# A change to a kernel

A Trainium2 kernel in Tile. Each change is traced through the code before it is run; then its result is given, and at the end why.

## The inputs

From the reference program:

~~~python
kernel_name = 'mk_flamingo_gated_d1_seqx_r2_4d1db9'
~~~

The reference program's inputs, by name, type and shape:

~~~text
x: float32 [8, 512, 512]
ctx_1024: float32 [8, 512, 512]
g_xattn: float32 [1]
g_ffn: float32 [1]
L0_xattn_Wq: float32 [512, 512]
L0_xattn_bq: float32 [512]
L0_xattn_Wk: float32 [512, 512]
L0_xattn_bk: float32 [512]
L0_xattn_Wv: float32 [512, 512]
L0_xattn_bv: float32 [512]
L0_xattn_Wo: float32 [512, 512]
L0_xattn_bo: float32 [512]
L0_ffn_Wr: float32 [512, 8]
L0_ffn_br: float32 [8]
L0_ffn_W1: float32 [8, 512, 2048]
L0_ffn_b1: float32 [8, 2048]
L0_ffn_W2: float32 [8, 2048, 512]
L0_ffn_b2: float32 [8, 512]
~~~

## The kernel

This version passes the check below.

~~~python
from contextlib import ExitStack
import concourse.bass as bass
import concourse.tile as tile
from concourse import mybir
from concourse.masks import make_identity, make_upper_triangular
from concourse._compat import with_exitstack
F32 = mybir.dt.float32
I32 = mybir.dt.int32
AF = mybir.ActivationFunctionType
ALU = mybir.AluOpType
AX = mybir.AxisListType
PSUM = bass.MemoryType.PSUM
DRAM = bass.MemoryType.DRAM
P = 128
B, S, D = 8, 512, 512
NH, HD = 16, 32
DC = D // P
TT = S // P
NT = B * TT
E, HID = 8, 2048
HC = HID // P
CAP = 615
CAPP = 624
HALF = CAPP // 2
ROWS = [P, P, P, P, CAPP - 4 * P]
NST = len(ROWS)
EPS = 1e-5
SCALE = 1.0 / float(HD) ** 0.5
TOP_BIT = 29
@with_exitstack
def gated_block(ctx: ExitStack, tc: tile.TileContext, a: dict, out: bass.AP):
    nc = tc.nc
    const = ctx.enter_context(tc.tile_pool(name="const", bufs=1))
    keep = ctx.enter_context(tc.tile_pool(name="keep", bufs=1))
    dram = ctx.enter_context(tc.tile_pool(name="dram", bufs=1, space=DRAM))
    ident = const.tile([P, P], F32, name="ident")
    make_identity(nc, ident)
    nhalf = const.tile([P, TT], F32, name="nhalf")
    nc.gpsimd.memset(nhalf, -0.5)
    def rows_of(ap, n, name):
        t = const.tile([P, n], F32, name=name)
        nc.sync.dma_start(out=t, in_=ap.partition_broadcast(P))
        return t
    xb = [keep.tile([P, TT, D], F32, name=f"xb{b}") for b in range(B)]
    logits = keep.tile([P, E, NT], F32, name="logits")
    xn_rows = dram.tile([B * S, D], F32, name="xn_rows")
    eo_rows = dram.tile([E * CAPP, D], F32, name="eo_rows")
    def load_x(b):
        nc.sync.dma_start(out=xb[b], in_=a["x"][b].rearrange("(j p) d -> p j d", p=P))
    load_x(0)
    tg_x = rows_of(a["g_xattn"], 1, "tg_x")
    nc.scalar.activation(tg_x, tg_x, AF.Tanh)
    tg_f = rows_of(a["g_ffn"], 1, "tg_f")
    nc.scalar.activation(tg_f, tg_f, AF.Tanh)
    br_b = rows_of(a["br"], E, "br_b")
    wr = const.tile([P, DC, E], F32, name="wr")
    nc.sync.dma_start(out=wr, in_=a["Wr"].rearrange("(c p) e -> p c e", p=P))
    def layer_norm(pool, src, dst_of):
        mv = pool.tile([P, TT, 2], F32, name="mv")
        for j in range(TT):
            st = pool.tile([P, 6], F32, name="bnst")
            nc.vector.bn_stats(st, src[:, j, :])
            nc.vector.bn_aggr(mv[:, j, :], st)
        rstd = pool.tile([P, TT], F32, name="rstd")
        nc.vector.tensor_scalar(rstd, mv[:, :, 1], EPS, None, ALU.add)
        nc.gpsimd.tensor_tensor(rstd, rstd, nhalf, ALU.pow)
        for j in range(TT):
            dst = dst_of(j)
            nc.vector.tensor_scalar(
                dst, src[:, j, :], mv[:, j, 0:1], rstd[:, j : j + 1], ALU.subtract, ALU.mult
            )
            yield j, dst
    with ExitStack() as at:
        wts = at.enter_context(tc.tile_pool(name="wts", bufs=1))
        acts = at.enter_context(tc.tile_pool(name="acts", bufs=1))
        probs = at.enter_context(tc.tile_pool(name="probs", bufs=2))
        small = at.enter_context(tc.tile_pool(name="small", bufs=4))
        ps_s = at.enter_context(tc.tile_pool(name="ps_s", bufs=2, space=PSUM))
        ps_t = at.enter_context(tc.tile_pool(name="ps_t", bufs=2, space=PSUM))
        ps_o = at.enter_context(tc.tile_pool(name="ps_o", bufs=2, space=PSUM))
        ctx_t, xn_t, q_t, k_t, v_s, o_t = {}, {}, {}, {}, {}, {}
        def load_ctx(b):
            ctx_t[b] = acts.tile([P, DC, S], F32, tag="ctx_t", name=f"ctx_t{b}")
            nc.sync.dma_start(out=ctx_t[b], in_=a["ctx_t"][b].rearrange("(c p) s -> p c s", p=P))
        w = {}
        def load_w(n):
            w[n] = wts.tile([P, DC, D], F32, name=f"w{n}")
            nc.sync.dma_start(out=w[n], in_=a[f"W{n}_t"].rearrange("(c p) o -> p c o", p=P))
        load_w("q")
        load_ctx(0)
        load_w("k")
        bq = wts.tile([P, DC], F32, name="bq")
        nc.sync.dma_start(out=bq, in_=a["bq_t"])
        bk = wts.tile([P, DC], F32, name="bk")
        nc.sync.dma_start(out=bk, in_=a["bk_t"])
        load_w("v")
        bv_b = wts.tile([P, D], F32, name="bv_b")
        nc.sync.dma_start(out=bv_b, in_=a["bv"].partition_broadcast(P))
        load_w("o")
        bo_b = wts.tile([P, D], F32, name="bo_b")
        nc.sync.dma_start(out=bo_b, in_=a["bo"].partition_broadcast(P))
        nc.vector.tensor_scalar(bo_b, bo_b, tg_x, None, ALU.mult)
        def transposed(src, dst):
            pt = ps_t.tile([P, DC, P], F32, tag="pt", name="pt")
            for c in range(DC):
                nc.tensor.transpose(pt[:, c, :], src[:, c * P : (c + 1) * P], ident)
            return pt, dst
        def ln1(b):
            xn_t[b] = acts.tile([P, DC, S], F32, tag="xn_t", name=f"xn_t{b}")
            def row(j):
                return probs.tile([P, D], F32, tag="xn", name="xn")
            for j, xn in layer_norm(small, xb[b], row):
                pt, dst = transposed(xn, xn_t[b][:, :, j * P : (j + 1) * P])
                nc.vector.tensor_copy(dst, pt)
        def qk(b):
            q_t[b] = acts.tile([P, DC, S], F32, tag="q_t", name=f"q_t{b}")
            k_t[b] = acts.tile([P, DC, S], F32, tag="k_t", name=f"k_t{b}")
            for c2 in range(DC // 2):
                for wt, src, dst, bias in ((w["q"], xn_t[b], q_t[b], bq), (w["k"], ctx_t[b], k_t[b], bk)):
                    ps = ps_s.tile([P, 2, S], F32, tag="ps", name="ps_qk")
                    for i in range(2):
                        c = 2 * c2 + i
                        for ic in range(DC):
                            nc.tensor.matmul(
                                ps[:, i, :],
                                lhsT=wt[:, ic, c * P : (c + 1) * P],
                                rhs=src[:, ic, :],
                                start=(ic == 0),
                                stop=(ic == DC - 1),
                            )
                        if i == 0:
                            nc.scalar.activation(dst[:, c, :], ps[:, i, :], AF.Identity, bias=bias[:, c : c + 1])
                        else:
                            nc.vector.tensor_scalar(dst[:, c, :], ps[:, i, :], bias[:, c : c + 1], None, ALU.add)
        def vv(b):
            v_s[b] = acts.tile([P, TT, D], F32, tag="v_s", name=f"v_s{b}")
            for j2 in range(TT // 2):
                ps = ps_s.tile([P, 2, S], F32, tag="ps", name="ps_v")
                for i in range(2):
                    j = 2 * j2 + i
                    for ic in range(DC):
                        nc.tensor.matmul(
                            ps[:, i, :],
                            lhsT=ctx_t[b][:, ic, j * P : (j + 1) * P],
                            rhs=w["v"][:, ic, :],
                            start=(ic == 0),
                            stop=(ic == DC - 1),
                        )
                    nc.vector.tensor_tensor(v_s[b][:, j, :], ps[:, i, :], bv_b, ALU.add)
        p_sb, p_t, po = {}, {}, {}
        def scores(u):
            b, hp, qc = u
            c, off = hp // 2, (hp % 2) * 64
            ps = ps_s.tile([P, 2, S], F32, tag="ps", name="ps_s")
            for i in range(2):
                r = slice(off + i * HD, off + (i + 1) * HD)
                nc.tensor.matmul(
                    ps[:, i, :],
                    lhsT=q_t[b][r, c, qc * P : (qc + 1) * P],
                    rhs=k_t[b][r, c, :],
                    start=True,
                    stop=True,
                )
            nm = small.tile([P, 2], F32, name="nm")
            nc.vector.tensor_reduce(nm, ps, AX.X, ALU.max)
            nc.vector.tensor_scalar(nm, nm, -SCALE, None, ALU.mult)
            pr = probs.tile([P, 2, S], F32, tag="pr", name="pr")
            rs = small.tile([P, 2], F32, name="rs")
            for i in range(2):
                nc.scalar.activation(
                    pr[:, i, :], ps[:, i, :], AF.Exp, bias=nm[:, i : i + 1], scale=SCALE, accum_out=rs[:, i : i + 1]
                )
            nc.vector.reciprocal(rs, rs)
            for i in range(2):
                nc.vector.tensor_scalar(pr[:, i, :], pr[:, i, :], rs[:, i : i + 1], None, ALU.mult)
            p_sb[u] = pr
        def transposes(u):
            b, hp, qc = u
            if qc == 0:
                p_t[b, hp] = [probs.tile([P, TT, S], F32, tag=f"p_t{i}", name=f"p_t{i}", bufs=1) for i in range(2)]
            pr = p_sb.pop(u)
            for i in range(2):
                pt, dst = transposed(pr[:, i, :], p_t[b, hp][i][:, :, qc * P : (qc + 1) * P])
                if i == 0:
                    nc.vector.tensor_copy(dst, pt)
                else:
                    nc.scalar.copy(dst, pt)
        def weighted(b, hp):
            c, off = hp // 2, (hp % 2) * 64
            if hp == 0:
                o_t[b] = acts.tile([P, DC, S], F32, tag="o_t", name=f"o_t{b}")
            if hp % 2 == 0:
                po[b] = ps_o.tile([P, S], F32, tag="po", name="po")
            pts = p_t.pop((b, hp))
            for i in range(2):
                h = 2 * hp + i
                for kc in range(TT):
                    nc.tensor.matmul(
                        po[b][off + i * HD : off + (i + 1) * HD, :],
                        lhsT=v_s[b][:, kc, h * HD : (h + 1) * HD],
                        rhs=pts[i][:, kc, :],
                        start=(kc == 0),
                        stop=(kc == TT - 1),
                    )
            if hp % 2 == 1:
                nc.vector.tensor_copy(o_t[b][:, c, :], po[b])
        def finish(b):
            for j2 in range(TT // 2):
                ps = ps_s.tile([P, 2, S], F32, tag="ps", name="ps_y")
                for i in range(2):
                    j = 2 * j2 + i
                    nc.gpsimd.tensor_tensor(xb[b][:, j, :], xb[b][:, j, :], bo_b, ALU.add)
                    for ic in range(DC):
                        nc.tensor.matmul(
                            ps[:, i, :],
                            lhsT=o_t[b][:, ic, j * P : (j + 1) * P],
                            rhs=w["o"][:, ic, :],
                            start=(ic == 0),
                            stop=(ic == DC - 1),
                        )
                    nc.vector.scalar_tensor_tensor(
                        xb[b][:, j, :], ps[:, i, :], tg_x, xb[b][:, j, :], ALU.mult, ALU.add
                    )
            def row(j):
                return probs.tile([P, D], F32, tag="xn", name="xn2")
            for j, xn in layer_norm(small, xb[b], row):
                t = b * TT + j
                nc.sync.dma_start(out=xn_rows[t * P : (t + 1) * P, :], in_=xn)
                xt = probs.tile([P, DC, P], F32, tag="xn2_t", name="xn2_t")
                pt, dst = transposed(xn, xt)
                nc.scalar.copy(dst, pt)
                pl = ps_t.tile([P, E], F32, tag="pt", name="pl")
                for c in range(DC):
                    nc.tensor.matmul(pl, lhsT=xt[:, c, :], rhs=wr[:, c, :], start=(c == 0), stop=(c == DC - 1))
                nc.vector.tensor_tensor(logits[:, :, t], pl, br_b, ALU.add)
        units = [(b, hp, qc) for b in range(B) for hp in range(NH // 2) for qc in range(TT)]
        ln1(0)
        qk(0)
        scores(units[0])
        vv(0)
        for n, u in enumerate(units):
            b, hp, qc = u
            if n + 1 < len(units):
                nxt = units[n + 1]
                if nxt[0] != b:
                    qk(b + 1)
                scores(nxt)
            if qc == 0 and n:
                prev = units[n - 1]
                weighted(prev[0], prev[1])
                if prev[0] != b:
                    vv(b)
                    finish(b - 1)
            transposes(u)
            if b + 1 < B and hp == 2 and qc == 0:
                load_x(b + 1)
                load_ctx(b + 1)
            if b + 1 < B and hp == 5 and qc == 0:
                ln1(b + 1)
        weighted(B - 1, NH // 2 - 1)
        finish(B - 1)
    rt = ctx.enter_context(tc.tile_pool(name="rt", bufs=1))
    wp = ctx.enter_context(tc.tile_pool(name="wp", bufs=3))
    hot = ctx.enter_context(tc.tile_pool(name="hot", bufs=2))
    ex = ctx.enter_context(tc.tile_pool(name="ex", bufs=2))
    ps_h = ctx.enter_context(tc.tile_pool(name="ps_h", bufs=3, space=PSUM))
    ps_a = ctx.enter_context(tc.tile_pool(name="ps_a", bufs=1, space=PSUM))
    full = [P, E, NT]
    def over_e(t):
        return t.unsqueeze(1).to_broadcast(full)
    def over_t(t):
        return t.unsqueeze(2).to_broadcast(full)
    def by_token(t):
        return t.rearrange("p e t -> p t e")
    def flat(t):
        return t.rearrange("p e t -> p (e t)")
    def rtile(name, shape=None, dt=F32):
        return rt.tile(full if shape is None else shape, dt, name=name)
    tt, stt, ts = nc.vector.tensor_tensor, nc.vector.scalar_tensor_tensor, nc.vector.tensor_scalar
    ones = rtile("ones", [P, P])
    nc.gpsimd.memset(ones, 1.0)
    before = rtile("before", [P, P])
    make_upper_triangular(nc, before, val=1.0, diag=False)
    e_m8 = rtile("e_m8")
    nc.gpsimd.iota(
        e_m8, [[1, E], [0, NT]], base=-E, channel_multiplier=0, allow_small_or_imprecise_dtypes=True
    )
    e_row = rtile("e_row")
    nc.gpsimd.iota(
        e_row, [[CAPP, E], [0, NT]], base=0, channel_multiplier=0, allow_small_or_imprecise_dtypes=True
    )
    tok = rtile("tok", [P, NT])
    nc.gpsimd.iota(tok, [[P, NT]], base=0, channel_multiplier=1, allow_small_or_imprecise_dtypes=True)
    lane = rtile("lane", [P, P])
    nc.gpsimd.iota(lane, [[1, P]], base=0, channel_multiplier=0, allow_small_or_imprecise_dtypes=True)
    tile_no = rtile("tile_no", [P, NST])
    nc.gpsimd.iota(tile_no, [[1, NST]], base=1, channel_multiplier=0, allow_small_or_imprecise_dtypes=True)
    carry = rtile("carry")
    nc.gpsimd.memset(carry, 1.0)
    nc.gpsimd.memset(carry[:, :, 0:1], 0.0)
    bits = rtile("bits", [P, TOP_BIT + 1], I32)
    for i in range(TOP_BIT + 1):
        nc.gpsimd.memset(bits[:, i : i + 1], 1 << i)
    b1 = rtile("b1", [P, E * HC])
    nc.sync.dma_start(out=b1, in_=a["b1_t"])
    mx = rtile("mx", [P, NT])
    nc.vector.tensor_reduce(mx, by_token(logits), AX.X, ALU.max)
    pr = rtile("pr_r")
    tt(pr, logits, over_e(mx), ALU.subtract)
    nc.scalar.activation(pr, pr, AF.Exp)
    sm = rtile("sm", [P, NT])
    nc.vector.tensor_reduce(sm, by_token(pr), AX.X, ALU.add)
    nc.vector.reciprocal(sm, sm)
    tt(pr, pr, over_e(sm), ALU.mult)
    def largest(p, k):
        m = rtile(f"m{k}", [P, NT])
        nc.vector.tensor_reduce(m, by_token(p), AX.X, ALU.max)
        oh = rtile(f"oh{k}")
        tt(oh, p, over_e(m), ALU.is_equal)
        stt(flat(oh), flat(oh), -float(E), flat(e_m8), ALU.mult, ALU.add)
        first = rtile(f"first{k}", [P, NT])
        nc.vector.tensor_reduce(first, by_token(oh), AX.X, ALU.min)
        ts(first, first, float(E), None, ALU.add)
        tt(oh, e_m8, over_e(first), ALU.is_equal)
        return m, oh
    m0, oh0 = largest(pr, 0)
    rest = rtile("rest")
    stt(flat(rest), flat(oh0), -2.0, flat(pr), ALU.mult, ALU.add)
    m1, oh1 = largest(rest, 1)
    gate = rtile("gate")
    chosen = rtile("chosen")
    tt(chosen, oh0, oh1, ALU.add)
    tt(gate, pr, chosen, ALU.mult)
    stt(flat(gate), flat(chosen), -1.0, flat(gate), ALU.add, ALU.add)
    hits = rtile("hits")
    def total(mask, name):
        part = rt.tile([P, E], F32, tag="part", name="part")
        nc.vector.tensor_reduce(part, mask, AX.X, ALU.add)
        ps = ps_h.tile([P, E], F32, tag="ph", name=name)
        nc.tensor.matmul(ps, lhsT=ones, rhs=part, start=True, stop=True)
        return ps
    thr = rtile("thr", [P, E], I32)
    nc.vector.memset(thr, 0)
    cand = rtile("cand", [P, E], I32)
    inc = rtile("inc", [P, E], I32)
    for i in range(TOP_BIT, -1, -1):
        tt(cand, thr, bits[:, i : i + 1].to_broadcast([P, E]), ALU.bitwise_or)
        tt(hits, gate, over_t(cand.bitcast(F32)), ALU.is_ge)
        cnt = total(hits, "cnt")
        ts(inc, cnt, float(CAP), float(1 << i), ALU.is_ge, ALU.mult)
        tt(thr, thr, inc, ALU.bitwise_or)
    def places(mask, dst):
        ps = ps_h.tile([P, 2, E * NT], F32, tag="ph", name="places")
        nc.tensor.matmul(ps[:, 0, :], lhsT=before, rhs=flat(mask), start=True, stop=True)
        nc.tensor.matmul(ps[:, 1, :], lhsT=ones, rhs=flat(mask), start=True, stop=True)
        tot = rt.tile([P, E * NT], F32, tag="tot", name="tot")
        nc.vector.tensor_copy(tot, ps[:, 1, :])
        run = rt.tile([P, E * NT], F32, tag="run", name="run")
        nc.vector.tensor_tensor_scan(run, flat(carry), tot, 0.0, ALU.mult, ALU.add)
        tt(run, run, tot, ALU.subtract)
        tt(flat(dst), ps[:, 0, :], run, ALU.add)
    sel = rtile("sel")
    ties = rtile("ties")
    pos = rtile("pos")
    need = rtile("need", [P, E])
    tt(sel, gate, over_t(thr.bitcast(F32)), ALU.is_gt)
    tt(ties, gate, over_t(thr.bitcast(F32)), ALU.is_equal)
    above = total(sel, "above")
    ts(need, above, -1.0, float(CAP), ALU.mult, ALU.add)
    places(ties, pos)
    tt(hits, pos, over_t(need), ALU.is_lt)
    tt(ties, ties, hits, ALU.mult)
    tt(sel, sel, ties, ALU.add)
    places(sel, pos)
    pos_i = rtile("pos_i", dt=I32)
    nc.vector.tensor_copy(pos_i, pos)
    lo_i = rtile("lo_i", dt=I32)
    ts(lo_i, pos_i, P - 1, None, ALU.bitwise_and)
    ts(pos_i, pos_i, 7, None, ALU.logical_shift_right)
    lo = rtile("lo")
    nc.vector.tensor_copy(lo, lo_i)
    hi = rtile("hi")
    nc.vector.tensor_copy(hi, pos_i)
    stt(flat(hi), flat(hi), 1.0, flat(sel), ALU.add, ALU.mult)
    slots = rtile("slots", [P, E, NST], I32)
    def slot_tokens(e):
        by_tile = hot.tile([P, NT, NST], F32, tag="by_tile", name="by_tile")
        tt(
            by_tile,
            hi[:, e, :].unsqueeze(2).to_broadcast([P, NT, NST]),
            tile_no.unsqueeze(1).to_broadcast([P, NT, NST]),
            ALU.is_equal,
        )
        tt(by_tile, by_tile, tok.unsqueeze(2).to_broadcast([P, NT, NST]), ALU.mult)
        ps = ps_h.tile([P, NST], F32, tag="ph", name="slot_ps")
        step = NT // 4
        for g in range(4):
            by_lane = hot.tile([P, step, P], F32, tag="by_lane", name="by_lane")
            tt(
                by_lane,
                lo[:, e, g * step : (g + 1) * step].unsqueeze(2).to_broadcast([P, step, P]),
                lane.unsqueeze(1).to_broadcast([P, step, P]),
                ALU.is_equal,
            )
            for j in range(step):
                t = g * step + j
                nc.tensor.matmul(
                    ps, lhsT=by_lane[:, j, :], rhs=by_tile[:, t, :], start=(t == 0), stop=(t == NT - 1)
                )
        nc.vector.tensor_copy(slots[:, e, :], ps)
    xg, xg_t = {}, {}
    def gather(e):
        slot_tokens(e)
        xg[e] = []
        for s, m in enumerate(ROWS):
            t = ex.tile([P, D], F32, tag="xg", name="xg", bufs=NST)
            nc.gpsimd.indirect_dma_start(
                out=t[:m, :],
                out_offset=None,
                in_=xn_rows[:, :],
                in_offset=bass.IndirectOffsetOnAxis(ap=slots[:m, e, s : s + 1], axis=0),
            )
            xg[e].append(t)
    def turn(e):
        xg_t[e] = ex.tile([P, DC, CAPP], F32, tag="xg_t", name="xg_t")
        for s, (t, m) in enumerate(zip(xg.pop(e), ROWS)):
            pt = ps_h.tile([P, DC, P], F32, tag="ph", name="pt_x")
            for c in range(DC):
                nc.tensor.transpose(pt[:, c, :m], t[:m, c * P : (c + 1) * P], ident[:m, :m])
            nc.vector.tensor_copy(xg_t[e][:, :, s * P : s * P + m], pt[:, :, :m])
    gather(0)
    pick = rtile("pick")
    rows, gs = [], []
    ts(pick, pos, float(CAP - 1), None, ALU.min)
    tt(pick, pick, e_row, ALU.add)
    for k, (oh, m) in enumerate(((oh0, m0), (oh1, m1))):
        tt(hits, oh, pick, ALU.mult)
        r = rtile(f"row{k}", [P, NT], I32)
        with nc.allow_low_precision(reason="whole numbers"):
            nc.vector.tensor_reduce(r, by_token(hits), AX.X, ALU.add)
        tt(hits, oh, sel, ALU.mult)
        g = rtile(f"gs{k}", [P, NT])
        nc.vector.tensor_reduce(g, by_token(hits), AX.X, ALU.add)
        tt(g, g, m, ALU.mult)
        ts(g, g, tg_f, None, ALU.mult)
        rows.append(r)
        gs.append(g)
    turn(0)
    gather(1)
    HG = 4
    for e in range(E):
        b2 = ex.tile([P, D], F32, tag="b2", name="b2")
        nc.sync.dma_start(out=b2, in_=a["b2"][e].partition_broadcast(P))
        acc = [ps_a.tile([P, D], F32, tag=f"acc{s}", name=f"acc{s}") for s in range(NST)]
        w1 = w2 = None
        pending = None
        def down(hc, h, w2):
            for s, m in enumerate(ROWS):
                nc.tensor.matmul(
                    acc[s][:m, :],
                    lhsT=h[:, s * P : s * P + m],
                    rhs=w2[:, hc % HG, :],
                    start=(hc == 0),
                    stop=(hc == HC - 1),
                )
        for hc in range(HC):
            if hc % HG == 0:
                g0 = hc * P
                w1 = wp.tile([P, DC, HG * P], F32, tag="w1", name="w1")
                nc.sync.dma_start(
                    out=w1, in_=a["W1"][e, :, g0 : g0 + HG * P].rearrange("(c p) h -> p c h", p=P)
                )
                w2 = wp.tile([P, HG, D], F32, tag="w2", name="w2")
                nc.sync.dma_start(
                    out=w2, in_=a["W2"][e, g0 : g0 + HG * P, :].rearrange("(c p) d -> p c d", p=P)
                )
            h = ex.tile([P, CAPP], F32, tag="h", name="h", bufs=3)
            for half in range(2):
                cols = slice(half * HALF, (half + 1) * HALF)
                ph = ps_h.tile([P, HALF], F32, tag="ph", name="ph")
                for c in range(DC):
                    nc.tensor.matmul(
                        ph,
                        lhsT=w1[:, c, (hc % HG) * P : (hc % HG + 1) * P],
                        rhs=xg_t[e][:, c, cols],
                        start=(c == 0),
                        stop=(c == DC - 1),
                    )
                nc.scalar.activation(h[:, cols], ph, AF.Silu, bias=b1[:, e * HC + hc : e * HC + hc + 1])
            if pending is not None:
                down(*pending)
            pending = (hc, h, w2)
            if hc == HC // 2 and e + 1 < E:
                turn(e + 1)
                if e + 2 < E:
                    gather(e + 2)
        down(*pending)
        for s, m in enumerate(ROWS):
            eo = ex.tile([P, D], F32, tag="eo", name="eo", bufs=4)
            tt(eo[:m, :], acc[s][:m, :], b2[:m, :], ALU.add)
            r0 = e * CAPP + s * P
            nc.sync.dma_start(out=eo_rows[r0 : r0 + m, :], in_=eo[:m, :])
    out_r = out.rearrange("b (j p) d -> (b j) p d", p=P)
    for t in range(NT):
        acc_x = xb[t // TT][:, t % TT, :]
        for k in range(2):
            y = ex.tile([P, D], F32, tag="xg", name="y", bufs=NST)
            nc.gpsimd.indirect_dma_start(
                out=y,
                out_offset=None,
                in_=eo_rows[:, :],
                in_offset=bass.IndirectOffsetOnAxis(ap=rows[k][:, t : t + 1], axis=0),
            )
            stt(acc_x, y, gs[k][:, t : t + 1], acc_x, ALU.mult, ALU.add)
        nc.sync.dma_start(out=out_r[t], in_=acc_x)
def kernel(**inputs):
    import numpy as np
    import concourse.bacc as bacc
    from concourse.bass_utils import run_bass_kernel_spmd as run
    g = {k.removeprefix("L0_xattn_").removeprefix("L0_ffn_"): np.asarray(v) for k, v in inputs.items()}
    arrays = {
        "x": g["x"],
        "ctx_t": g["ctx_1024"].transpose(0, 2, 1),
        "g_xattn": g["g_xattn"],
        "g_ffn": g["g_ffn"],
        **{f"W{n}_t": g[f"W{n}"].T for n in "qkvo"},
        "bq_t": g["bq"].reshape(DC, P).T,
        "bk_t": g["bk"].reshape(DC, P).T,
        "bv": g["bv"],
        "bo": g["bo"],
        "Wr": g["Wr"],
        "br": g["br"],
        "W1": g["W1"],
        "b1_t": g["b1"].reshape(E * HC, P).T,
        "W2": g["W2"],
        "b2": g["b2"],
    }
    arrays = {f"in_{k}": np.ascontiguousarray(v) for k, v in arrays.items()}
    nc = bacc.Bacc("TRN2", target_bir_lowering=False, num_devices=1)
    aps = {
        k.removeprefix("in_"): nc.dram_tensor(k, v.shape, mybir.dt.from_np(v.dtype), kind="ExternalInput").ap()
        for k, v in arrays.items()
    }
    out = nc.dram_tensor("out_x", (B, S, D), F32, kind="ExternalOutput").ap()
    with tile.TileContext(nc) as tc:
        gated_block(tc, aps, out)
    r = run(nc, [arrays], core_ids=[0])
    return r.results[0]["out_x"]
~~~

## The check

Each version is built for the chip and then run in the instruction-level simulator with its race detector on. The run must end, and the outputs must be finite and agree with the reference within bounds. A version can fail by a data race, a semaphore race, a deadlock, NaN or inf, wrong values, a read of memory that it has not written, or a refusal by the build. The simulator fills memory that was never written with NaN and refuses most reads of bytes that still belong to an earlier tile. Tile gives a tile its slot at its first write; tiles of one tag take their slots in the order in which the code first writes them, while other ready work may be reordered; a deadlock over slots is found when the kernel is built.

## Change 1, to the kernel above

~~~diff
--- before.py
+++ after.py
@@ -14,6 +14,7 @@
 P = 128
 B, S, D = 8, 512, 512
 NH, HD = 16, 32
+QH = P // HD
 DC = D // P
 TT = S // P
 NT = B * TT
@@ -35,230 +36,305 @@
     dram = ctx.enter_context(tc.tile_pool(name="dram", bufs=1, space=DRAM))
     ident = const.tile([P, P], F32, name="ident")
     make_identity(nc, ident)
-    nhalf = const.tile([P, TT], F32, name="nhalf")
+    nhalf = const.tile([P, 1], F32, name="nhalf")
     nc.gpsimd.memset(nhalf, -0.5)
     def rows_of(ap, n, name):
         t = const.tile([P, n], F32, name=name)
         nc.sync.dma_start(out=t, in_=ap.partition_broadcast(P))
         return t
-    xb = [keep.tile([P, TT, D], F32, name=f"xb{b}") for b in range(B)]
     logits = keep.tile([P, E, NT], F32, name="logits")
     xn_rows = dram.tile([B * S, D], F32, name="xn_rows")
+    x1_rows = dram.tile([B * S, D], F32, name="x1_rows")
     eo_rows = dram.tile([E * CAPP, D], F32, name="eo_rows")
-    def load_x(b):
-        nc.sync.dma_start(out=xb[b], in_=a["x"][b].rearrange("(j p) d -> p j d", p=P))
-    load_x(0)
     tg_x = rows_of(a["g_xattn"], 1, "tg_x")
     nc.scalar.activation(tg_x, tg_x, AF.Tanh)
     tg_f = rows_of(a["g_ffn"], 1, "tg_f")
     nc.scalar.activation(tg_f, tg_f, AF.Tanh)
-    br_b = rows_of(a["br"], E, "br_b")
+    br_c = const.tile([E, 1], F32, name="br_c")
+    nc.sync.dma_start(out=br_c, in_=a["br"].rearrange("(e o) -> e o", o=1))
     wr = const.tile([P, DC, E], F32, name="wr")
     nc.sync.dma_start(out=wr, in_=a["Wr"].rearrange("(c p) e -> p c e", p=P))
-    def layer_norm(pool, src, dst_of):
-        mv = pool.tile([P, TT, 2], F32, name="mv")
-        for j in range(TT):
-            st = pool.tile([P, 6], F32, name="bnst")
-            nc.vector.bn_stats(st, src[:, j, :])
-            nc.vector.bn_aggr(mv[:, j, :], st)
-        rstd = pool.tile([P, TT], F32, name="rstd")
-        nc.vector.tensor_scalar(rstd, mv[:, :, 1], EPS, None, ALU.add)
-        nc.gpsimd.tensor_tensor(rstd, rstd, nhalf, ALU.pow)
-        for j in range(TT):
-            dst = dst_of(j)
-            nc.vector.tensor_scalar(
-                dst, src[:, j, :], mv[:, j, 0:1], rstd[:, j : j + 1], ALU.subtract, ALU.mult
-            )
-            yield j, dst
     with ExitStack() as at:
         wts = at.enter_context(tc.tile_pool(name="wts", bufs=1))
-        acts = at.enter_context(tc.tile_pool(name="acts", bufs=1))
+        acts = at.enter_context(tc.tile_pool(name="acts", bufs=2))
         probs = at.enter_context(tc.tile_pool(name="probs", bufs=2))
         small = at.enter_context(tc.tile_pool(name="small", bufs=4))
         ps_s = at.enter_context(tc.tile_pool(name="ps_s", bufs=2, space=PSUM))
         ps_t = at.enter_context(tc.tile_pool(name="ps_t", bufs=2, space=PSUM))
-        ps_o = at.enter_context(tc.tile_pool(name="ps_o", bufs=2, space=PSUM))
-        ctx_t, xn_t, q_t, k_t, v_s, o_t = {}, {}, {}, {}, {}, {}
-        def load_ctx(b):
-            ctx_t[b] = acts.tile([P, DC, S], F32, tag="ctx_t", name=f"ctx_t{b}")
-            nc.sync.dma_start(out=ctx_t[b], in_=a["ctx_t"][b].rearrange("(c p) s -> p c s", p=P))
+        ps_p = at.enter_context(tc.tile_pool(name="ps_p", bufs=1, space=PSUM))
+        ps_o = at.enter_context(tc.tile_pool(name="ps_o", bufs=1, space=PSUM))
+        x_in, ctx_t, xn_t, q_t, k_t, v_s, o_t = {}, {}, {}, {}, {}, {}, {}
         w = {}
         def load_w(n):
             w[n] = wts.tile([P, DC, D], F32, name=f"w{n}")
             nc.sync.dma_start(out=w[n], in_=a[f"W{n}_t"].rearrange("(c p) o -> p c o", p=P))
-        load_w("q")
-        load_ctx(0)
-        load_w("k")
-        bq = wts.tile([P, DC], F32, name="bq")
-        nc.sync.dma_start(out=bq, in_=a["bq_t"])
-        bk = wts.tile([P, DC], F32, name="bk")
-        nc.sync.dma_start(out=bk, in_=a["bk_t"])
-        load_w("v")
-        bv_b = wts.tile([P, D], F32, name="bv_b")
-        nc.sync.dma_start(out=bv_b, in_=a["bv"].partition_broadcast(P))
-        load_w("o")
-        bo_b = wts.tile([P, D], F32, name="bo_b")
-        nc.sync.dma_start(out=bo_b, in_=a["bo"].partition_broadcast(P))
-        nc.vector.tensor_scalar(bo_b, bo_b, tg_x, None, ALU.mult)
-        def transposed(src, dst):
+        def load_ctx(b):
+            ctx_t[b] = acts.tile([P, DC, S], F32, tag="ctx_t", name=f"ctx_t{b}")
+            nc.sync.dma_start(out=ctx_t[b], in_=a["ctx_t"][b].rearrange("(c p) s -> p c s", p=P))
+        def load_x(b, j, use):
+            t = acts.tile([P, D], F32, tag=f"x_{use}", name=f"x_{use}", bufs=4)
+            nc.sync.dma_start(out=t, in_=a["x"][b, j * P : (j + 1) * P, :])
+            x_in[use, b, j] = t
+        def load_bias(n):
+            t = wts.tile([P, DC], F32, name=f"b{n}")
+            nc.sync.dma_start(out=t, in_=a[f"b{n}_t"])
+            return t
+        stat = {}
+        def norm_stats(key, src):
+            mv = small.tile([P, 2], F32, name="mv")
+            st = small.tile([P, 6], F32, name="bnst")
+            nc.vector.bn_stats(st, src)
+            nc.vector.bn_aggr(mv, st)
+            rstd = small.tile([P, 1], F32, name="rstd")
+            nc.vector.tensor_scalar(rstd, mv[:, 1:2], EPS, None, ALU.add)
+            nc.gpsimd.tensor_tensor(rstd, rstd, nhalf, ALU.pow)
+            stat[key] = (src, mv, rstd)
+        def norm_apply(key):
+            src, mv, rstd = stat.pop(key)
+            xn = probs.tile([P, D], F32, tag="xn", name="xn", bufs=3)
+            nc.vector.tensor_scalar(xn, src, mv[:, 0:1], rstd, ALU.subtract, ALU.mult)
+            return xn
+        def turned(src):
             pt = ps_t.tile([P, DC, P], F32, tag="pt", name="pt")
             for c in range(DC):
                 nc.tensor.transpose(pt[:, c, :], src[:, c * P : (c + 1) * P], ident)
-            return pt, dst
-        def ln1(b):
-            xn_t[b] = acts.tile([P, DC, S], F32, tag="xn_t", name=f"xn_t{b}")
-            def row(j):
-                return probs.tile([P, D], F32, tag="xn", name="xn")
-            for j, xn in layer_norm(small, xb[b], row):
-                pt, dst = transposed(xn, xn_t[b][:, :, j * P : (j + 1) * P])
-                nc.vector.tensor_copy(dst, pt)
-        def qk(b):
-            q_t[b] = acts.tile([P, DC, S], F32, tag="q_t", name=f"q_t{b}")
-            k_t[b] = acts.tile([P, DC, S], F32, tag="k_t", name=f"k_t{b}")
-            for c2 in range(DC // 2):
-                for wt, src, dst, bias in ((w["q"], xn_t[b], q_t[b], bq), (w["k"], ctx_t[b], k_t[b], bk)):
-                    ps = ps_s.tile([P, 2, S], F32, tag="ps", name="ps_qk")
-                    for i in range(2):
-                        c = 2 * c2 + i
-                        for ic in range(DC):
-                            nc.tensor.matmul(
-                                ps[:, i, :],
-                                lhsT=wt[:, ic, c * P : (c + 1) * P],
-                                rhs=src[:, ic, :],
-                                start=(ic == 0),
-                                stop=(ic == DC - 1),
-                            )
-                        if i == 0:
-                            nc.scalar.activation(dst[:, c, :], ps[:, i, :], AF.Identity, bias=bias[:, c : c + 1])
-                        else:
-                            nc.vector.tensor_scalar(dst[:, c, :], ps[:, i, :], bias[:, c : c + 1], None, ALU.add)
-        def vv(b):
-            v_s[b] = acts.tile([P, TT, D], F32, tag="v_s", name=f"v_s{b}")
-            for j2 in range(TT // 2):
-                ps = ps_s.tile([P, 2, S], F32, tag="ps", name="ps_v")
-                for i in range(2):
-                    j = 2 * j2 + i
-                    for ic in range(DC):
-                        nc.tensor.matmul(
-                            ps[:, i, :],
-                            lhsT=ctx_t[b][:, ic, j * P : (j + 1) * P],
-                            rhs=w["v"][:, ic, :],
-                            start=(ic == 0),
-                            stop=(ic == DC - 1),
-                        )
-                    nc.vector.tensor_tensor(v_s[b][:, j, :], ps[:, i, :], bv_b, ALU.add)
-        p_sb, p_t, po = {}, {}, {}
+            return pt
+        rows_n = {}
+        def ln1_stats(b, j):
+            norm_stats((1, b, j), x_in.pop((1, b, j)))
+        def ln1_apply(b, j):
+            rows_n[1, b, j] = norm_apply((1, b, j))
+        def ln1_turn(b, j):
+            if j == 0:
+                xn_t[b] = acts.tile([P, DC, S], F32, tag="xn_t", name=f"xn_t{b}")
+            pt = turned(rows_n.pop((1, b, j)))
+            nc.scalar.copy(xn_t[b][:, :, j * P : (j + 1) * P], pt)
+        def ln2_stats(b, j):
+            norm_stats((2, b, j), x_in[2, b, j])
+        def ln2_apply(b, j):
+            t = b * TT + j
+            xn = norm_apply((2, b, j))
+            nc.sync.dma_start(out=x1_rows[t * P : (t + 1) * P, :], in_=x_in.pop((2, b, j)))
+            nc.sync.dma_start(out=xn_rows[t * P : (t + 1) * P, :], in_=xn)
+            rows_n[2, b, j] = xn
+        def ln2_turn(b, j):
+            xt = probs.tile([P, DC, P], F32, tag="xn2_t", name="xn2_t")
+            pt = turned(rows_n.pop((2, b, j)))
+            nc.scalar.copy(xt, pt)
+            rows_n[3, b, j] = xt
+        def route(b, j):
+            t = b * TT + j
+            xt = rows_n.pop((3, b, j))
+            pl = ps_t.tile([P, P], F32, tag="pt", name="pl")
+            for c in range(DC):
+                nc.tensor.matmul(pl[:E, :], lhsT=wr[:, c, :], rhs=xt[:, c, :], start=(c == 0), stop=(c == DC - 1))
+            lt = small.tile([E, P], F32, name="lt")
+            nc.scalar.activation(lt, pl[:E, :], AF.Identity, bias=br_c)
+            rows_n[4, b, j] = lt
+        def route_turn(b, j):
+            pl = ps_t.tile([P, E], F32, tag="pt", name="pl_t")
+            nc.tensor.transpose(pl, rows_n.pop((4, b, j)), ident[:E, :E])
+            nc.vector.tensor_copy(logits[:, :, b * TT + j], pl)
+        def group(lhs, rhs):
+            ps = ps_p.tile([P, S], F32, tag="pj", name="pj")
+            for ic in range(DC):
+                nc.tensor.matmul(ps, lhsT=lhs(ic), rhs=rhs(ic), start=(ic == 0), stop=(ic == DC - 1))
+            return ps
+        def cols(i):
+            return slice(i * P, (i + 1) * P)
+        def proj_q(b, c):
+            ps = group(lambda ic: w["q"][:, ic, cols(c)], lambda ic: xn_t[b][:, ic, :])
+            q_t[b, c] = acts.tile([P, S], F32, tag="q_t", name="q_t")
+            nc.scalar.activation(q_t[b, c], ps, AF.Identity, bias=bq[:, c : c + 1], scale=SCALE)
+        def proj_k(b, c):
+            ps = group(lambda ic: w["k"][:, ic, cols(c)], lambda ic: ctx_t[b][:, ic, :])
+            k_t[b, c] = acts.tile([P, S], F32, tag="k_t", name="k_t")
+            nc.scalar.activation(k_t[b, c], ps, AF.Identity, bias=bk[:, c : c + 1])
+        def proj_v(b, j):
+            if j == 0:
+                v_s[b] = acts.tile([P, TT, D], F32, tag="v_s", name=f"v_s{b}")
+            ps = group(lambda ic: ctx_t[b][:, ic, cols(j)], lambda ic: w["v"][:, ic, :])
+            nc.vector.tensor_tensor(v_s[b][:, j, :], ps, bv_b, ALU.add)
+        def proj_o(b, j):
+            x = x_in[2, b, j]
+            nc.gpsimd.tensor_tensor(x, x, bo_b, ALU.add)
+            ps = group(lambda ic: o_t[b][:, ic, cols(j)], lambda ic: w["o"][:, ic, :])
+            nc.vector.scalar_tensor_tensor(x, ps, tg_x, x, ALU.mult, ALU.add)
+        p_sb, p_t, sums, recips = {}, {}, {}, {}
         def scores(u):
-            b, hp, qc = u
-            c, off = hp // 2, (hp % 2) * 64
-            ps = ps_s.tile([P, 2, S], F32, tag="ps", name="ps_s")
-            for i in range(2):
-                r = slice(off + i * HD, off + (i + 1) * HD)
+            b, c, qc = u
+            if qc == 0:
+                sums[b, c] = small.tile([P, TT, QH], F32, name="sums", bufs=2)
+            ps = [ps_s.tile([P, 2, S], F32, tag="s", name="s") for _ in range(2)]
+            for i in range(QH):
+                r = slice(i * HD, (i + 1) * HD)
                 nc.tensor.matmul(
-                    ps[:, i, :],
-                    lhsT=q_t[b][r, c, qc * P : (qc + 1) * P],
-                    rhs=k_t[b][r, c, :],
+                    ps[i // 2][:, i % 2, :],
+                    lhsT=q_t[b, c][r, cols(qc)],
+                    rhs=k_t[b, c][r, :],
                     start=True,
                     stop=True,
                 )
-            nm = small.tile([P, 2], F32, name="nm")
-            nc.vector.tensor_reduce(nm, ps, AX.X, ALU.max)
-            nc.vector.tensor_scalar(nm, nm, -SCALE, None, ALU.mult)
-            pr = probs.tile([P, 2, S], F32, tag="pr", name="pr")
-            rs = small.tile([P, 2], F32, name="rs")
+            nm = small.tile([P, QH], F32, name="nm")
             for i in range(2):
+                nc.vector.tensor_reduce(nm[:, 2 * i : 2 * i + 2], ps[i], AX.X, ALU.max, negate=True)
+            return ps, nm
+        def soften(u, ps, nm):
+            b, c, qc = u
+            pr = probs.tile([P, QH, S], F32, tag="pr", name="pr")
+            for i in range(QH):
                 nc.scalar.activation(
-                    pr[:, i, :], ps[:, i, :], AF.Exp, bias=nm[:, i : i + 1], scale=SCALE, accum_out=rs[:, i : i + 1]
+                    pr[:, i, :],
+                    ps[i // 2][:, i % 2, :],
+                    AF.Exp,
+                    bias=nm[:, i : i + 1],
+                    accum_out=sums[b, c][:, qc, i : i + 1],
                 )
-            nc.vector.reciprocal(rs, rs)
-            for i in range(2):
-                nc.vector.tensor_scalar(pr[:, i, :], pr[:, i, :], rs[:, i : i + 1], None, ALU.mult)
             p_sb[u] = pr
-        def transposes(u):
-            b, hp, qc = u
-            if qc == 0:
-                p_t[b, hp] = [probs.tile([P, TT, S], F32, tag=f"p_t{i}", name=f"p_t{i}", bufs=1) for i in range(2)]
-            pr = p_sb.pop(u)
-            for i in range(2):
-                pt, dst = transposed(pr[:, i, :], p_t[b, hp][i][:, :, qc * P : (qc + 1) * P])
-                if i == 0:
-                    nc.vector.tensor_copy(dst, pt)
-                else:
-                    nc.scalar.copy(dst, pt)
-        def weighted(b, hp):
-            c, off = hp // 2, (hp % 2) * 64
-            if hp == 0:
+        def turn_heads(u, heads, evict):
+            b, c, qc = u
+            if qc == 0 and heads[0] == 0:
+                p_t[b, c] = [
+                    probs.tile([P, TT, S], F32, tag=f"p_t{i}", name=f"p_t{i}", bufs=1) for i in range(QH)
+                ]
+            for i in heads:
+                pt = turned(p_sb[u][:, i, :])
+                evict(p_t[b, c][i][:, :, cols(qc)], pt)
+        def weighted(b, c):
+            if c == 0:
                 o_t[b] = acts.tile([P, DC, S], F32, tag="o_t", name=f"o_t{b}")
-            if hp % 2 == 0:
-                po[b] = ps_o.tile([P, S], F32, tag="po", name="po")
-            pts = p_t.pop((b, hp))
-            for i in range(2):
-                h = 2 * hp + i
-                for kc in range(TT):
+            rc = small.tile([P, TT, QH], F32, name="rc", bufs=2)
+            nc.vector.reciprocal(rc, sums.pop((b, c)))
+            wide = small.tile([P, TT, QH, HD], F32, name="wide", bufs=1)
+            nc.gpsimd.tensor_copy(wide, rc.unsqueeze(3).to_broadcast([P, TT, QH, HD]))
+            po = ps_o.tile([P, S], F32, tag="po", name="po")
+            pts = p_t.pop((b, c))
+            for kc in range(TT):
+                for i in range(QH):
+                    h = QH * c + i
                     nc.tensor.matmul(
-                        po[b][off + i * HD : off + (i + 1) * HD, :],
+                        po[i * HD : (i + 1) * HD, :],
                         lhsT=v_s[b][:, kc, h * HD : (h + 1) * HD],
                         rhs=pts[i][:, kc, :],
                         start=(kc == 0),
                         stop=(kc == TT - 1),
                     )
-            if hp % 2 == 1:
-                nc.vector.tensor_copy(o_t[b][:, c, :], po[b])
-        def finish(b):
-            for j2 in range(TT // 2):
-                ps = ps_s.tile([P, 2, S], F32, tag="ps", name="ps_y")
-                for i in range(2):
-                    j = 2 * j2 + i
-                    nc.gpsimd.tensor_tensor(xb[b][:, j, :], xb[b][:, j, :], bo_b, ALU.add)
-                    for ic in range(DC):
-                        nc.tensor.matmul(
-                            ps[:, i, :],
-                            lhsT=o_t[b][:, ic, j * P : (j + 1) * P],
-                            rhs=w["o"][:, ic, :],
-                            start=(ic == 0),
-                            stop=(ic == DC - 1),
-                        )
-                    nc.vector.scalar_tensor_tensor(
-                        xb[b][:, j, :], ps[:, i, :], tg_x, xb[b][:, j, :], ALU.mult, ALU.add
-                    )
-            def row(j):
-                return probs.tile([P, D], F32, tag="xn", name="xn2")
-            for j, xn in layer_norm(small, xb[b], row):
-                t = b * TT + j
-                nc.sync.dma_start(out=xn_rows[t * P : (t + 1) * P, :], in_=xn)
-                xt = probs.tile([P, DC, P], F32, tag="xn2_t", name="xn2_t")
-                pt, dst = transposed(xn, xt)
-                nc.scalar.copy(dst, pt)
-                pl = ps_t.tile([P, E], F32, tag="pt", name="pl")
-                for c in range(DC):
-                    nc.tensor.matmul(pl, lhsT=xt[:, c, :], rhs=wr[:, c, :], start=(c == 0), stop=(c == DC - 1))
-                nc.vector.tensor_tensor(logits[:, :, t], pl, br_b, ALU.add)
-        units = [(b, hp, qc) for b in range(B) for hp in range(NH // 2) for qc in range(TT)]
-        ln1(0)
-        qk(0)
-        scores(units[0])
-        vv(0)
-        for n, u in enumerate(units):
-            b, hp, qc = u
-            if n + 1 < len(units):
-                nxt = units[n + 1]
-                if nxt[0] != b:
-                    qk(b + 1)
-                scores(nxt)
-            if qc == 0 and n:
-                prev = units[n - 1]
-                weighted(prev[0], prev[1])
-                if prev[0] != b:
-                    vv(b)
-                    finish(b - 1)
-            transposes(u)
-            if b + 1 < B and hp == 2 and qc == 0:
-                load_x(b + 1)
-                load_ctx(b + 1)
-            if b + 1 < B and hp == 5 and qc == 0:
-                ln1(b + 1)
-        weighted(B - 1, NH // 2 - 1)
-        finish(B - 1)
+            pt = ps_t.tile([P, TT, P], F32, tag="pt", name="pt_r")
+            for qc in range(TT):
+                nc.tensor.transpose(pt[:, qc, :], wide[:, qc, :, :].rearrange("p h d -> p (h d)"), ident)
+            over = probs.tile([P, S], F32, tag="over", name="over", bufs=1)
+            nc.scalar.copy(over, pt.rearrange("p c q -> p (c q)"))
+            nc.vector.tensor_tensor(o_t[b][:, c, :], po, over, ALU.mult)
+        def on_act(dst, src):
+            nc.scalar.copy(dst, src)
+        def on_dve(dst, src):
+            nc.vector.tensor_copy(dst, src)
+        def tasks(b, c, qc):
+            nb, nc_ = (b, c + 1) if c + 1 < DC else (b + 1, 0)
+            main, more = [], []
+            if qc == 0 and nb < B:
+                main.append((proj_q, nb, nc_))
+            if qc == 1 and nb < B:
+                main.append((proj_k, nb, nc_))
+            if qc == 2 and b + 1 < B:
+                main.append((proj_v, b + 1, c))
+            if qc == 3 and b > 0:
+                main.append((proj_o, b - 1, c))
+            if b + 1 < B:
+                for j in {0: (0,), 1: (1,), 2: (2, 3), 3: ()}[c]:
+                    step = (ln1_stats, ln1_apply, ln1_turn)
+                    if qc < 3:
+                        more.append((step[qc], b + 1, j))
+            pb, pc = (b, c - 1) if c else (b - 1, DC - 1)
+            if pb > 0:
+                more.append(((ln2_stats, ln2_apply, ln2_turn, route)[qc], pb - 1, pc))
+            ppb, ppc = (pb, pc - 1) if pc else (pb - 1, DC - 1)
+            if ppb > 0 and qc == 0:
+                more.append((route_turn, ppb - 1, ppc))
+            return main, more
+        def loads(b, c, qc):
+            if qc == 2 and c == 2 and b + 2 < B:
+                load_ctx(b + 2)
+            if qc == 0:
+                if b + 1 < B and c == 0:
+                    for j in range(2, TT):
+                        load_x(b + 1, j, 1)
+                if b + 2 < B and c == 3:
+                    for j in range(2):
+                        load_x(b + 2, j, 1)
+                if b > 0:
+                    load_x(b - 1, c, 2)
+        with tc.manual_schedule():
+            for j in range(TT):
+                load_x(0, j, 1)
+            load_w("q")
+            load_ctx(0)
+            load_w("k")
+            bq = load_bias("q")
+            nc.vector.tensor_scalar(bq, bq, SCALE, None, ALU.mult)
+            bk = load_bias("k")
+            load_w("v")
+            bv_b = wts.tile([P, D], F32, name="bv_b")
+            nc.sync.dma_start(out=bv_b, in_=a["bv"].partition_broadcast(P))
+            load_w("o")
+            bo_b = wts.tile([P, D], F32, name="bo_b")
+            nc.sync.dma_start(out=bo_b, in_=a["bo"].partition_broadcast(P))
+            nc.vector.tensor_scalar(bo_b, bo_b, tg_x, None, ALU.mult)
+            for j in range(TT):
+                ln1_stats(0, j)
+                ln1_apply(0, j)
+                ln1_turn(0, j)
+            load_ctx(1)
+            for j in range(2):
+                load_x(1, j, 1)
+            proj_q(0, 0)
+            proj_k(0, 0)
+            units = [(b, c, qc) for b in range(B) for c in range(DC) for qc in range(TT)]
+            soften(units[0], *scores(units[0]))
+            for j in range(TT):
+                proj_v(0, j)
+            for n, u in enumerate(units):
+                b, c, qc = u
+                loads(b, c, qc)
+                main, more = tasks(b, c, qc)
+                nxt = units[n + 1] if n + 1 < len(units) else None
+                if nxt:
+                    ps, nm = scores(nxt)
+                if qc:
+                    turn_heads(u, (0, 1), on_act)
+                if nxt:
+                    soften(nxt, ps, nm)
+                for f, *args in main:
+                    f(*args)
+                if qc == 0:
+                    if n:
+                        weighted(*units[n - 1][:2])
+                    turn_heads(u, (0, 1), on_act)
+                for f, *args in more:
+                    f(*args)
+                turn_heads(u, (2, 3), on_dve)
+                p_sb.pop(u)
+            weighted(B - 1, DC - 1)
+            ln2_stats(B - 2, DC - 1)
+            ln2_apply(B - 2, DC - 1)
+            ln2_turn(B - 2, DC - 1)
+            route_turn(B - 2, DC - 2)
+            route(B - 2, DC - 1)
+            for j in range(TT):
+                load_x(B - 1, j, 2)
+            for j in range(TT + 2):
+                if j < TT:
+                    proj_o(B - 1, j)
+                    ln2_stats(B - 1, j)
+                if 1 <= j <= TT:
+                    ln2_apply(B - 1, j - 1)
+                    ln2_turn(B - 1, j - 1)
+                if j == 1:
+                    route_turn(B - 2, DC - 1)
+                if j > 1:
+                    route(B - 1, j - 2)
+            for j in range(TT):
+                route_turn(B - 1, j)
     rt = ctx.enter_context(tc.tile_pool(name="rt", bufs=1))
     wp = ctx.enter_context(tc.tile_pool(name="wp", bufs=3))
     hot = ctx.enter_context(tc.tile_pool(name="hot", bufs=2))
@@ -502,7 +578,8 @@
             nc.sync.dma_start(out=eo_rows[r0 : r0 + m, :], in_=eo[:m, :])
     out_r = out.rearrange("b (j p) d -> (b j) p d", p=P)
     for t in range(NT):
-        acc_x = xb[t // TT][:, t % TT, :]
+        acc_x = ex.tile([P, D], F32, tag="x1", name="x1", bufs=4)
+        nc.sync.dma_start(out=acc_x, in_=x1_rows[t * P : (t + 1) * P, :])
         for k in range(2):
             y = ex.tile([P, D], F32, tag="xg", name="y", bufs=NST)
             nc.gpsimd.indirect_dma_start(
~~~

### Trace

1. Hunks in order.
 - Constants: `QH = P // HD` = 4; `nhalf` shrinks to [P, 1].
 - `xb` (SBUF) goes; DRAM `x1_rows` comes; `br_b` becomes `br_c` [8, 1].
 - Pools: `acts` has 2 buffers; `ps_p` (1) is new; `ps_o` has 1; `ps_s` keeps two 4 KiB tiles of tag "s".
 - `layer_norm` is split into stats, apply and turn, per row tile, with tags "xn" (3), "xn2_t" (2), "mv", "rstd", "bnst", "lt" (4).
 - Projections go one chunk at a time through "pj"; SCALE moves into q.
 - Scores take four heads; normalisation moves behind `weighted` through `rc`, `wide`, `over`.
 - A pipeline of `tasks` and `loads` runs under `tc.manual_schedule()`.
 - The final loop loads `x1` tiles from `x1_rows`.

2. PSUM space. "s": 2 x 2 banks = 4; "pt": 2; "pj": 1; "po": 1. The sum is 8 of 8 banks. The later phase keeps 3 + 5 = 8. It fits.

3. SBUF in attention, per partition. `wts` 4 x 8 + 4 = 36 KiB. `acts`: ctx_t 16, x_1 8, x_2 8, xn_t 16, q_t 4, k_t 4, v_s 16, o_t 16 = 88. `probs`: xn 6, xn2_t 4, pr 16, p_t 32, over 2 = 60. `small`, constants and logits are about 6. Total about 190 KiB, against about 208 usable. In the last phase 64 KiB of `xb` leaves and 8 KiB of `x1` comes. It fits.

4. Does manual order close a cycle over slots? If the code order is kept on each engine, a cycle needs a tile's first write to precede, in the code, the last access of the slot's old holder. Each tag is tested.
 - "s": one `scores` takes both slots. In trip n, `scores(nxt)` follows `soften(u, ...)` of trip n-1, the last reader. Closed.
 - "pr": trip n writes pr(n+1) while pr(n) lives; pr(n-1) was last read by `turn_heads(u, (2, 3), on_dve)` in trip n-1. Two suffice.
 - p_t0..3, one buffer: at qc = 0 `weighted(*units[n - 1][:2])` stands above `turn_heads(u, (0, 1), on_act)`, so the old tiles are read first; heads 2 and 3 come later still.
 - "sums": (b,c+1) is first written in trip (b,c,3) and (b,c) popped in (b,c+1,0). Two live, two buffers.

5. q_t and k_t, two buffers. `proj_q` for (b,c+1) is at (b,c,0); the slot held (b,c-1), whose last scores went out in trip (b,c-1,2). `proj_k` is at (b,c,1), and the first scores of (b,c+1) are at (b,c,3). Both are written before use and after the old readers.

6. ctx_t. `load_ctx(b + 2)` at (b,2,2) replaces ctx_t[b]. Is a read of it left? `proj_k(b, 3)` is at (b,2,1) and `proj_v(b, ...)` ran during b-1. None is left. v_s[b+1] starts at (b,0,2), and v_s[b-1] was last read by `weighted(b-1, 3)` at (b,0,0). o_t[b] starts at (b,1,0), with o_t[b-2] last read by `proj_o(b-2, 3)` at (b-1,3,3).

7. x_1 tiles, four slots. Order: (0,0..3), (1,0), (1,1), then (1,2), (1,3) at (0,0,0), then (2,0), (2,1) at (0,3,0). (2,0) replaces (1,0), applied at (0,0,1). (2,2) at (1,0,0) replaces (1,2), applied at (0,2,1). Every `x_in.pop((1, b, j))` finds its key: j = 2, 3 for b+1 are loaded at c = 0 and used at c = 2. xn_t[b+1] is complete at (b,2,2), before `proj_q(b+1, 0)` at (b,3,0).

8. "xn", three slots. The worst case is c = 2, qc = 1: two `ln1_apply` and one `ln2_apply`, three tiles, all turned at qc = 2. Exactly enough, and `mv` and `rstd` have four.

9. Second norm timing. `load_x(b - 1, c, 2)` at (b,c,0), `proj_o(b-1, c)` at (b,c,3), ln2 steps of (b-1,c) in the next c at qc 0 to 2, `route` at qc 3, `route_turn` at the following qc 0. First: proj_o(0,0) at (1,0,3), ln2_stats(0,0) at (1,1,0). At (2,0): pb = 1, pc = 3, so ln2(0,3), after proj_o(0,3) at (1,3,3). At (7,3,0) route_turn(6,1); at (7,3,3) route(6,2). The tail does ln2(6,3), route_turn(6,2), route(6,3), and route_turn(6,3) at j = 1. For row 7: apply j-1, route j-2, last route at j = 5, then four turns. All 32 logit columns are written once. The tail's "lt" tiles (7,0..3) take four slots; the one of (6,3) was read at j = 1. "xn2_t": ln2_turn(7,2) at j = 3 follows route(7,0) at j = 2.

10. Arithmetic. `bq` is scaled by SCALE and q is `scale=SCALE, bias=bq`, so q = SCALE(xW + b). The negated maximum (`negate=True`) is then the bias of an unscaled Exp, giving exp(s - max). That this argument negates the result is taken from its name; the Trainium skill does not say. Sums per query sit at [query, qc, head]; `wide[:, qc, :, :]` flattened is [query, 32h+d], and its transpose is [32h+d, query], exactly the layout of `po`. `tensor_tensor(o_t[b][:, c, :], po, over, ALU.mult)` is thus the deferred division. The softmax is unchanged.

11. Accumulation in `po`. With kc outside and head inside, four groups are open at once in one bank. Does `start` of head 1 clear head 0's bits? Each writes partitions 32i to 32i+31, and the Trainium skill's PSUM page says the cleared zone is the bank times the quadrants written, and that groups in different quadrants are independent. All four use K = 128, so no differing row tiles meet. Closed by that page.

12. Row tiles in `scores`. Heads use row tiles 0, 32, 64, 96, and write `ps[i // 2][:, i % 2, :]`. Each S row is 512 fp32 = 2 KiB, so four separate banks. The same-bank hazard between row tiles cannot arise within a unit; the next unit waits for the slots.

13. New operands. `tensor_copy(wide, ...)` on GpSimd reads and writes SBUF only. `po` is the only PSUM input of its VectorE product, `over` being SBUF. `pl[:E, :]` is [8, 128] from M = 8; `lt` [8, 128] transposes with `ident[:E, :E]` to [128, 8]. `br_c` is per expert, a partition of `pl`, so the bias matches. `rstd` and `nhalf` are both [P, 1].

14. Names. `cols` is a function here and later becomes a slice in the expert loop; all its calls are before that. `bq`, `bk`, `bv_b`, `bo_b` are closures, bound before the first projection. `nc_` does not hide `nc`.

15. x1_rows. `ln2_apply` stores x after proj_o has updated it, and the t-th 128 rows are reloaded into `acc_x` in the final loop. It is a `dram` pool tile, tracked as xn_rows is; all 32 blocks are stored. With four `x1` slots, the load of t+4 waits for the output store of t, which is earlier in code. No cycle.

16. Weighing. No step ended in a fault. The riskiest new access is the interleaved accumulation in `po`, closed by quadrant independence; next is the reuse of single-buffer p_t, closed by `weighted` standing before `turn_heads`. Residual doubt lies in what `manual_schedule` does inside, which is not printed. The forecast is that the version passes.

Verdict before the run: it passes the check (chance of passing: 84 in 100).

### Result

The version passed the check. It also gave the right result on a Trainium2 chip.

## Why change 1 passed

A near version deadlocked:

~~~text
DeadlockException: Deadlock detected!
Tile x_1_135 (needed by I-136, InstDMACopy from kernel.py::76) is waiting for a slot of tag 'x_1' (without tag= or offset=, a tile's tag is its name) of pool 'acts' (bufs=4); all of that tag's slots are held by x_1_110, x_1_112, x_1_114, x_1_116.
If the tiles on a line above must be live at the same time, raise bufs= for their tag or give some of them another tag.
  line 622, in kernel: with tile.TileContext(nc) as tc:
~~~

From that version to this one:

~~~diff
--- before.py
+++ after.py
@@ -277,7 +277,4 @@
             bv_b = wts.tile([P, D], F32, name="bv_b")
             nc.sync.dma_start(out=bv_b, in_=a["bv"].partition_broadcast(P))
-            load_ctx(1)
-            for j in range(2):
-                load_x(1, j, 1)
             load_w("o")
             bo_b = wts.tile([P, D], F32, name="bo_b")
@@ -288,4 +285,7 @@
                 ln1_apply(0, j)
                 ln1_turn(0, j)
+            load_ctx(1)
+            for j in range(2):
+                load_x(1, j, 1)
             proj_q(0, 0)
             proj_k(0, 0)
~~~

The change keeps input rows in four "x_1" slots (`bufs=4`) in place of the resident `xb`, inside `with tc.manual_schedule():`. The four `load_x(0, j, 1)` fill those slots, so a fifth load must wait for a row of batch 0 to be let go.

Each such row is last read in `ln1_apply(0, j)`, through `norm_apply`. In this version the loop of `ln1_stats`, `ln1_apply` and `ln1_turn` for batch 0 stands above `for j in range(2): load_x(1, j, 1)`. The old readers therefore come first in code order.

The near version had those two loads and `load_ctx(1)` above `load_w("o")`, before that loop. Its message says x_1_135 waits for a slot of tag 'x_1' while x_1_110, x_1_112, x_1_114 and x_1_116 hold all four. The message gives no row indices, but tiles of one tag are first written in code order. The four holders, numbered two apart as four loads in a row are, are therefore the rows of batch 0, and the waiting tile is the fifth of the tag, `load_x(1, 0, 1)`. Their releasing reads stood later in the code.

`load_ctx(1)` moved too, but "ctx_t" has two buffers and only batch 0 held one, so it is not the cause.

The rule, taken from the message and the fixed order of the code, is that under the manual schedule a slot's old reader must stand before the write that reuses it, unless that reader waits neither for that write nor for anything queued behind it on its engine. The later loads keep it as well: (2,0) at trip (0,3,0) takes the slot of (1,0), applied at (0,0,1).

The trace in hindsight. The general rule in step 4 is the one that decides it, and the x_1 walk in step 7 is where it had to be applied. The reuse that broke in the near version, (1,0) taking the slot of (0,0) before the first trip, was listed in step 7 but never tested; its tests begin with (2,0) and (2,2).

Step 4 is false in "Each tag is tested": it tests "s", "pr", p_t0 to p_t3 and "sums", and no step tests the slots of "x_2".

Step 16 ranks `po` as the riskiest access and misses this order.

The pass settles the doubt about `manual_schedule` as far as this version goes. It does not by itself settle the guess in step 10 that `negate=True` negates the maximum: the same bias enters the Exp and its sum, so a shift of the wrong sign would cancel in the softmax unless the Exp overflowed.

To carry over. When a change puts loads under a manual schedule with a fixed number of slots, count the loads before the main loop too, and check that the last read of each slot's old tile stands above the load that reuses it.
